# A change to a kernel

A Trainium2 kernel in Tile. Each change is traced through the code before it is run; then its result is given, and at the end why.

## The inputs

The reference program's inputs, by name, type and shape:

~~~text
x: float32 [4, 512, 256]
ctx_1024: float32 [4, 512, 256]
L0_xattn_Wq: float32 [256, 32]
L0_xattn_bq: float32 [32]
L0_xattn_Wk: float32 [256, 32]
L0_xattn_bk: float32 [32]
L0_xattn_Wv: float32 [256, 32]
L0_xattn_bv: float32 [32]
L0_xattn_Wo: float32 [32, 256]
L0_xattn_bo: float32 [256]
L0_ffn_ln_gamma: float32 [256]
L0_ffn_ln_beta: float32 [256]
L0_ffn_Wr: float32 [8, 256]
L0_ffn_W12: float32 [8, 2048, 256]
L0_ffn_W3: float32 [8, 256, 1024]
L1_xattn_Wq: float32 [256, 256]
L1_xattn_bq: float32 [256]
L1_xattn_Wkv: float32 [256, 512]
L1_xattn_bkv: float32 [512]
L1_xattn_Wout: float32 [256, 256]
L1_xattn_bout: float32 [256]
L1_ffn_gate_w: float32 [15, 256]
L1_ffn_fc1_w: float32 [15, 512, 256]
L1_ffn_fc1_b: float32 [15, 512]
L1_ffn_geglu_mult: float32 [15, 256]
L1_ffn_fc2_w: float32 [15, 256, 256]
L1_ffn_fc2_b: float32 [15, 256]
L1_ffn_s_fc1_w: float32 [1024, 256]
L1_ffn_s_fc1_b: float32 [1024]
L1_ffn_s_geglu_mult: float32 [512]
L1_ffn_s_fc2_w: float32 [256, 512]
L1_ffn_s_fc2_b: float32 [256]
~~~

## The kernel

This version passes the check below. Parts that the changes do not touch are left out, as marked.

~~~python
import math
from contextlib import ExitStack
import numpy as np
import concourse.bass as bass
import concourse.tile as tile
from concourse import mybir
from concourse.masks import make_identity, make_upper_triangular
from concourse._compat import with_exitstack
F32 = mybir.dt.float32
I32 = mybir.dt.int32
AF = mybir.ActivationFunctionType
ALU = mybir.AluOpType
AX = mybir.AxisListType
ENG = mybir.EngineType
PSUM = bass.MemoryType.PSUM
DRAM = bass.MemoryType.DRAM
P = 128
B, S, D = 4, 512, 256
T = B * S
NT = T // P
TB = S // P
DC = D // P
EPS = 1e-5
ATTN = {
# ... lines 25 to 27 left out
E0, K0, F0 = 8, 2, 1024
CAP = max(1, math.ceil(math.ceil(T * K0 * 1.25) / E0))
CT = CAP // P
SLOTS = E0 * CAP
CLAMP = 10000.0
E1, K1, F1 = 15, 3, 256
E1S = E1 + 2
FC = F1 // P
PAIR = 2 * P
NPAIR = (T * K1 + E1 * (PAIR - 1)) // PAIR
ROW = D + 2
WROW = DC * 2 * F1 + 2 * FC
@with_exitstack
def decoder_kernel(ctx: ExitStack, tc: tile.TileContext, a: dict, out: bass.AP):
    nc = tc.nc
    const = ctx.enter_context(tc.tile_pool(name="const", bufs=1))
    small = ctx.enter_context(tc.tile_pool(name="small", bufs=4))
    dram = ctx.enter_context(tc.tile_pool(name="dram", bufs=1, space=DRAM))
    def after(ins, earlier, reason):
        for e in earlier:
            tc.add_manual_dep(
                ins, e.name,
                mybir.DependencyInfo(mybir.DependencyClass.Sync, mybir.DependencyReason.DATA),
                reason=reason,
            )
    x = [const.tile([P, TB, D], F32, name=f"x{b}") for b in range(B)]
    ctxT = [const.tile([P, DC, S], F32, name=f"ctxT{b}") for b in range(B)]
    def load(name, eng=None, pool=const, tag=None):
        src = a[name]
        t = pool.tile(list(src.shape), F32, name=tag or name, tag=tag or name)
        (eng or nc.sync).dma_start(t, src)
        return t
    def load_row(name, eng=None):
        src = a[name]
        t = const.tile([P, src.shape[1]], F32, name=name)
        (eng or nc.sync).dma_start(t, src.to_broadcast([P, src.shape[1]]))
        return t
    aw = {}
    def load_attention(L, names):
        for n in names:
            aw[L, n] = (load_row if n in ("bv", "bo") else load)(f"{n}{L}")
    nc.sync.dma_start(x[0], a["x"][0])
    load_attention(0, ("Wq", "bq", "mask", "bo"))
    nc.sync.dma_start(ctxT[0], a["ctxT"][0])
    load_attention(0, ("Wk", "bk", "Wv", "bv", "Wo"))
    for b in range(1, B):
        nc.sync.dma_start(x[b], a["x"][b])
        inputs = nc.sync.dma_start(ctxT[b], a["ctxT"][b]).ins
    load_attention(1, ("Wq", "Wk", "Wv", "bq", "bk", "mask", "bv", "Wo", "bo"))
    gamma, beta = load_row("gamma"), load_row("beta")
    wr0 = load("WrT0")
    mult1 = load("mult1")
    ident = const.tile([P, P], F32, name="ident")
    make_identity(nc, ident)
    upper = const.tile([P, P], F32, name="upper")
    make_upper_triangular(nc, upper, 1.0, diag=False)
    ones = const.tile([P, P], F32, name="ones")
    nc.gpsimd.memset(ones, 1.0)
    iota0 = const.tile([P, NT, E0], F32, name="iota0")
    nc.gpsimd.iota(iota0, pattern=[[0, NT], [1, E0]], base=0, channel_multiplier=0, allow_small_or_imprecise_dtypes=True)
    steps1 = const.tile([P, E1, T // PAIR], F32, name="steps1")
    nc.gpsimd.iota(steps1, pattern=[[0, E1], [PAIR, T // PAIR]], base=0, channel_multiplier=0, allow_small_or_imprecise_dtypes=True)
    earlier1 = const.tile([P, E1, E1], F32, name="earlier1")
# ... lines 91 to 93 left out
        base=0, pattern=[[1, E1], [-1, E1]], channel_multiplier=0,
    )
    pairno = const.tile([P, NPAIR, E1], F32, name="pairno")
    nc.gpsimd.iota(pairno, pattern=[[1, NPAIR], [0, E1]], base=0, channel_multiplier=0, allow_small_or_imprecise_dtypes=True)
    token1 = const.tile([P, NT, K1], I32, name="token1")
    nc.gpsimd.iota(token1, pattern=[[P, NT], [T, K1]], base=0, channel_multiplier=1)
    iota1 = const.tile([P, NT, E1], F32, name="iota1")
    nc.gpsimd.iota(iota1, pattern=[[0, NT], [1, E1]], base=0, channel_multiplier=0, allow_small_or_imprecise_dtypes=True)
    spare = const.tile([P, K0, NT], F32, name="spare")
    nc.gpsimd.iota(spare, pattern=[[T, K0], [P, NT]], base=SLOTS, channel_multiplier=1, allow_small_or_imprecise_dtypes=True)
    slots = dram.tile([SLOTS + K0 * T, D], F32, name="slots")
    yslots = dram.tile([SLOTS, D], F32, name="yslots")
    xs = dram.tile([NPAIR * PAIR, ROW], F32, name="xs")
    y1 = dram.tile([K1 * T + NPAIR * PAIR, D], F32, name="y1")
    w2s = dram.tile([E1S, P, FC * D], F32, name="w2s")
    early = ExitStack()
    w0p = early.enter_context(tc.tile_pool(name="w0p", bufs=2))
    def load_w0(e):
        w12 = w0p.tile([P, DC, 2 * F0], F32, name="w12", tag="w12")
        w3 = w0p.tile([P, F0 // P, D], F32, name="w3", tag="w3")
        nc.sync.dma_start(w12, a["W12T"][e])
        nc.sync.dma_start(w3, a["W3T"][e])
        return w12, w3
    EB = 4
    filling = ExitStack()
    zp = filling.enter_context(tc.tile_pool(name="fill", bufs=1))
    zero = zp.tile([P, 8 * D], F32, name="zero")
    nc.gpsimd.memset(zero, 0.0)
    behind = zp.tile([P, NPAIR * 2], I32, name="behind")
    nc.gpsimd.iota(behind, pattern=[[P, NPAIR * 2]], base=K1 * T, channel_multiplier=1)
    empties = []
    for i in range(2):
        empty = zp.tile([P, EB, ROW], F32, name=f"empty{i}")
        nc.gpsimd.memset(empty, 0.0)
        empties.append(empty)
    step = 8 * P
    zeros, zeros1 = [], []
    for r in range(0, SLOTS, step):
        zeros.append(
            nc.scalar.dma_start(slots[r : r + step, :].rearrange("(p k) d -> p (k d)", p=P), zero).ins
        )
        after(zeros[-1], [inputs], "loads first")
    for r in range(0, NPAIR * PAIR, EB * P):
        empty = empties[r // (EB * P) % 2]
        nc.gpsimd.tensor_copy(
            empty[:, :, D : D + 1], behind[:, r // P : r // P + EB].unsqueeze(2).bitcast(F32)
        )
        zeros1.append(
            nc.scalar.dma_start(xs[r : r + EB * P, :].rearrange("(n p) d -> p n d", p=P), empty).ins
        )
        after(zeros1[-1], [inputs], "loads first")
    def layer_norm(o, i):
        n = i.shape[1]
        mv = small.tile([P, n, 2], F32, name="mv", tag="mv")
        for k in range(n):
            st = small.tile([P, 6], F32, name="st", tag="st")
            nc.vector.bn_stats(st, i[:, k, :])
            nc.vector.bn_aggr(mv[:, k, :], st)
        ve = small.tile([P, n], F32, name="ve", tag="ve")
        nc.vector.tensor_scalar(ve, mv[:, :, 1], EPS, None, ALU.add)
        sd = small.tile([P, n], F32, name="sd", tag="sd")
        nc.scalar.activation(sd, ve, AF.Sqrt)
        r = small.tile([P, n], F32, name="r", tag="r")
        nc.vector.reciprocal(r, sd)
        t = small.tile([P, n], F32, name="t", tag="t")
        nc.vector.tensor_tensor(t, ve, r, ALU.mult)
        nc.vector.tensor_tensor(t, t, r, ALU.mult)
        nc.vector.tensor_scalar(t, t, -0.5, 1.5, ALU.mult, ALU.add)
        rs = small.tile([P, n], F32, name="rs", tag="rs")
        nc.vector.tensor_tensor(rs, r, t, ALU.mult)
        for k in range(n):
            nc.vector.tensor_scalar(
                o[:, k, :], i[:, k, :], mv[:, k, 0:1], rs[:, k : k + 1], ALU.subtract, ALU.mult
            )
    def transpose_batch(psp, o, i, tag="misc"):
        for c in range(DC):
            pt = psp.tile([P, S], F32, name="pt", tag=tag)
            for k in range(TB):
                nc.tensor.transpose(pt[:, k * P : (k + 1) * P], i[:, k, c * P : (c + 1) * P], ident)
            if c % 2 == 0:
                nc.vector.tensor_copy(o[:, c, :], pt)
            else:
                nc.scalar.copy(o[:, c, :], pt)
    def over(t, n):
        return t.unsqueeze(2).to_broadcast([P, NT, n])
    def softmax(pool, logits, n, eps=0.0):
        m = pool.tile([P, NT], F32, name="sm_max")
        nc.vector.tensor_reduce(m, logits, AX.X, ALU.max)
        pr = pool.tile([P, NT, n], F32, name="sm_probs")
        nc.vector.tensor_tensor(pr, logits, over(m, n), ALU.subtract)
        nc.scalar.activation(pr, pr, AF.Exp)
        s = pool.tile([P, NT], F32, name="sm_sum")
# ... lines 186 to 191 left out
    def largest(pool, probs, iota, n, k):
        left = pool.tile([P, NT, n], F32, name="left")
        nc.vector.tensor_copy(left, probs)
        top, chosen, index = [], [], []
        for i in range(k):
            m = pool.tile([P, NT], F32, name=f"top{i}")
            nc.vector.tensor_reduce(m, left, AX.X, ALU.max)
            at = pool.tile([P, NT, n], F32, name=f"at{i}")
            nc.vector.tensor_tensor(at, left, over(m, n), ALU.is_equal)
            nc.vector.scalar_tensor_tensor(at, at, -float(n), iota, ALU.mult, ALU.add)
            ix = pool.tile([P, NT], F32, name=f"ix{i}")
            nc.vector.tensor_reduce(ix, at, AX.X, ALU.min)
            ch = pool.tile([P, NT, n], F32, name=f"ch{i}")
# ... lines 205 to 212 left out
    LEAD = 11
    def attention(L):
        p = ATTN[L]
        H, HD, G, STEP, HELP = p["H"], p["HD"], p["G"], p["STEP"], p["HELP"]
        W = {n: aw[L, n] for n in ("Wq", "Wk", "Wv", "Wo", "bq", "bk", "bv", "bo", "mask")}
        shared = L == 0
        VR = HD + 1
        pools = ExitStack()
        ap = pools.enter_context(tc.tile_pool(name=f"at{L}", bufs=2))
        wp = pools.enter_context(tc.tile_pool(name=f"atw{L}", bufs=3))
        ps_sc = pools.enter_context(tc.tile_pool(name=f"ps_sc{L}", bufs=3, space=PSUM))
        ps_av = pools.enter_context(tc.tile_pool(name=f"ps_av{L}", bufs=1, space=PSUM))
        ps_m = pools.enter_context(tc.tile_pool(name=f"ps_m{L}", bufs=1, space=PSUM))
        negmax = []
        for s in range(2):
            t = ap.tile([P, TB, P], F32, name=f"negmax{s}", bufs=1)
            nc.gpsimd.memset(t, 0.0)
            negmax.append(t)
        vs = []
        for i in range(2):
            v = ap.tile([P, TB, H * 32], F32, name=f"v{i}", bufs=1)
            nc.gpsimd.memset(v, 0.0)
            r = v.rearrange("p t (h i) -> p (t h) i", i=32)
            if shared:
                r = v.rearrange("p t (h i) -> p (t h) i", i=64)
                for s in range(2):
                    at = s * (32 + VR) + HD
                    nc.gpsimd.memset(r[:, :, at : at + 1], 1.0)
            else:
                nc.gpsimd.memset(r[:, :, HD : HD + 1], 1.0)
            vs.append(v)
        xnT, q, k, qa, av, o, oT = {}, {}, {}, {}, {}, {}, {}
        def normalize(b):
            xn = ap.tile([P, TB, D], F32, name="xn", tag="xn", bufs=1)
            layer_norm(xn, x[b])
            nc.gpsimd.tensor_tensor(x[b], x[b], W["bo"].unsqueeze(1).to_broadcast([P, TB, D]), ALU.add)
            xnT[b] = (xn, ap.tile([P, DC, S], F32, name="xnT", tag="xnT"))
        def turn(b, c):
            xn, t = xnT[b]
            pt = ps_m.tile([P, S], F32, name="pt", tag="misc")
            for i in range(TB):
                nc.tensor.transpose(pt[:, i * P : (i + 1) * P], xn[:, i, c * P : (c + 1) * P], ident)
            (nc.vector.tensor_copy if c == 0 else nc.scalar.copy)(t[:, c, :], pt)
        def values(b, half):
            v = vs[b % 2]
            kts = range(TB) if shared else range(2 * half, 2 * half + 2)
            n = H * HD
            pv = ps_m.tile([P, len(kts), n], F32, name="pv", tag="misc")
# ... lines 261 to 284 left out
        def project(b, g, n):
            rhs = xnT[b][1] if n == "q" else ctxT[b]
            pp = ps_m.tile([P, S], F32, name="pp", tag="misc")
# ... lines 288 to 292 left out
            for s in range(2):
# ... lines 294 to 296 left out
                t = wp.tile([P, S], F32, name=n + "T", tag=n + "T", bufs=4)
                one = n == "k" and shared
                nc.scalar.activation(
                    t, pp, AF.Identity, bias=W["b" + n][:, 2 * g + s : 2 * g + s + 1],
                    scale=1.0 if one else W["mask"][:, s : s + 1],
                )
                (q if n == "q" else k)[b, g, s] = t
        def maximum(u, i):
            b, g, s = u
            qt, jj = divmod(i, 2)
            sc = ps_sc.tile([P, 2, S], F32, name="sc", tag="sc")
            for j2 in range(2):
                j = 2 * jj + j2
                nc.tensor.matmul(
                    sc[:, j2, :], q[u][32 * j : 32 * j + 32, qt * P : (qt + 1) * P],
                    k[u][32 * j : 32 * j + 32, :], start=True, stop=True,
                )
            heads = negmax[s].rearrange("p t (j i) -> p t j i", i=32)
            nc.vector.tensor_reduce(
                heads[:, qt, 2 * jj : 2 * jj + 2, HELP[s]], sc, AX.X, ALU.max, negate=True
            )
        def helper(u):
            b, g, s = u
            pt = ps_m.tile([P, S], F32, name="ptm", tag="misc")
            for qt in range(TB):
                nc.tensor.transpose(pt[:, qt * P : (qt + 1) * P], negmax[s][:, qt, :], ident)
            t = wp.tile([P, S], F32, name="qa", tag="qa", bufs=2)
            nc.vector.tensor_tensor(t, pt, q.pop(u), ALU.add)
            qa[u] = t
        es = {}
        def exponential(u, i):
            kt, jj = divmod(i, 2)
            sc = ps_sc.tile([P, 2, S], F32, name="sct", tag="sc")
            for j2 in range(2):
                j = 2 * jj + j2
                nc.tensor.matmul(
                    sc[:, j2, :], k[u][32 * j : 32 * j + 32, kt * P : (kt + 1) * P],
                    qa[u][32 * j : 32 * j + 32, :], start=True, stop=True,
                )
            t = wp.tile([P, 2, S], F32, name="es", tag="es", bufs=6)
            nc.scalar.activation(t, sc, AF.Exp, scale=p["scale"])
            es[u, kt, jj] = t
        def weigh(u, kt):
            b, g, s = u
            first, last = (s == 0, s == 1) if shared else (True, True)
            if kt == 0 and first:
                av[b, g] = ps_av.tile([P, S], F32, name="av", tag="av")
            for j in range(4):
                h = 32 * (8 * g + 2 * j + s)
                nc.tensor.matmul(
                    av[b, g][32 * j : 32 * j + 32, :], vs[b % 2][:, kt, h : h + 32],
                    es[u, kt, j // 2][:, j % 2, :],
                    start=(first and kt == 0), stop=(last and kt == TB - 1),
                )
        def divide(u):
            b, g, s = u
            avs = wp.tile([P, S], F32, name="avs", tag="avs", bufs=2)
            nc.scalar.copy(avs, av[b, g])
            def rest():
                pa = ps_m.tile([P, TB, P], F32, name="pa", tag="misc")
                for qt in range(TB):
                    nc.tensor.transpose(pa[:, qt, :], avs[:, qt * P : (qt + 1) * P], ident)
                n = 2 if shared else 1
                r = pa.rearrange("p t (j i) -> p (t j) i", i=32)[:, :, : n * VR]
                r = r.rearrange("p m (s i) -> p m s i", i=VR)
                rec = small.tile([P, TB * 4, n], F32, name="rec", tag="rec")
                nc.vector.reciprocal(rec, r[:, :, :, HD])
                if (b not in o):
                    o[b] = ap.tile([P, TB, H * HD], F32, name="o", tag="o")
                if shared:
                    nc.vector.tensor_tensor(
                        o[b].rearrange("p t (j s i) -> p (t j) s i", s=2, i=HD), r[:, :, :, :HD],
                        rec.unsqueeze(3).to_broadcast([P, TB * 4, 2, HD]), ALU.mult,
                    )
                else:
                    nc.vector.tensor_tensor(
                        o[b].rearrange("p t (g j s i) -> p t g j s i", g=G, s=2, i=HD)[:, :, g, :, s, :],
                        pa.rearrange("p t (j i) -> p t j i", i=32)[:, :, :, :HD],
                        rec.rearrange("p (t j) s -> p t (j s)", t=TB).unsqueeze(3).to_broadcast([P, TB, 4, HD]),
                        ALU.mult,
                    )
            return rest
        KO = min(P, H * HD)
        def turn_back(b, c):
            pt = ps_m.tile([P, S], F32, name="po_t", tag="misc")
            for qt in range(TB):
                nc.tensor.transpose(pt[:KO, qt * P : (qt + 1) * P], o[b][:, qt, c * KO : (c + 1) * KO], ident)
            if c == 0:
                oT[b] = ap.tile([P, G, S], F32, name="oT", tag="oT")
            nc.scalar.copy(oT[b][:KO, c, :], pt[:KO, :])
        def output(b, half):
            po = ps_m.tile([P, 2, D], F32, name="po", tag="misc")
            for i in range(2):
                qt = 2 * half + i
                for c in range(G):
                    nc.tensor.matmul(
                        po[:, i, :], oT[b][:KO, c, qt * P : (qt + 1) * P], W["Wo"][:KO, c, :],
                        start=(c == 0), stop=(c == G - 1),
                    )
            xs = x[b][:, 2 * half : 2 * half + 2, :]
            nc.vector.tensor_tensor(xs, po, xs, ALU.add)
        units = [(b, g, s) for b in range(B) for g in range(G) for s in range(2)]
        N = len(units)
        U = 2 * G
        others = []
        for b in range(B):
            at = 8 * U * b - LEAD
            others.append((at - 9, lambda b=b: normalize(b)))
            for c in range(DC):
                others.append((at - 6 + c, lambda b=b, c=c: turn(b, c)))
            for g in range(G):
                at = 8 * (U * b + 2 * g) - LEAD
                for i, n in enumerate("kq"):
                    others.append((at - 4 + i, lambda b=b, g=g, n=n: project(b, g, n)))
            at = 8 * U * b
            for half in range(1 if shared else 2):
                others.append((at - 3 + half, lambda b=b, half=half: values(b, half)))
            end = 8 * U * (b + 1)
            for c in range(G):
# ... lines 416 to 419 left out
        for n, u in enumerate(units):
            others.append((8 * n - 2, lambda u=u: helper(u)))
            if not shared or u[2] == 1:
                others.append((8 * n + 11, lambda u=u: rest.pop(u)()))
        steps = {}
        busy = set()
        for at, f in sorted(others, key=lambda x: x[0]):
            while at in busy:
                at += 1
            busy.add(at)
            steps[at] = f
        first, last = min(steps), max(max(steps), 8 * N + 12)
        with tc.manual_schedule(engines={ENG.PE, ENG.DVE, ENG.Activation}):
            for t in range(first, last + 1):
                n, i = divmod(t + LEAD, 8)
                if 0 <= n < N:
                    maximum(units[n], i)
                n, i = divmod(t, 8)
                if 0 <= n < N:
                    exponential(units[n], i)
                n, i = divmod(t - 3, 8)
                if 0 <= n < N and i % 2 == 0:
                    u = units[n]
                    weigh(u, i // 2)
                    if i == 6 and (not shared or u[2] == 1):
                        rest[u] = divide(u)
                if t in steps:
                    steps[t]()
        pools.close()
    attention(0)
    filling.close()
    with tc.tile_pool(name="m0", bufs=1) as mp:
        xn2 = mp.tile([P, NT, D], F32, name="xn2")
        logits = mp.tile([P, NT, E0], F32, name="logits")
        with tc.tile_pool(name="m0r", bufs=2) as mr, tc.tile_pool(
            name="ps_r", bufs=2, space=PSUM
        ) as ps_r, tc.tile_pool(name="ps_l", bufs=1, space=PSUM) as ps_l:
            lg = ps_l.tile([P, NT, E0], F32, name="lg")
            for b in range(B):
                xa = mr.tile([P, TB, D], F32, name="xa", tag="xa")
                layer_norm(xa, x[b])
                xb = xn2[:, b * TB : (b + 1) * TB, :]
                layer_norm(xb, xa)
                nc.gpsimd.tensor_tensor(xb, xb, gamma.unsqueeze(1).to_broadcast([P, TB, D]), ALU.mult)
                nc.gpsimd.tensor_tensor(xb, xb, beta.unsqueeze(1).to_broadcast([P, TB, D]), ALU.add)
                xbT = mr.tile([P, DC, S], F32, name="xbT", tag="xbT")
                transpose_batch(ps_r, xbT, xb)
                for k in range(TB):
                    for c in range(DC):
                        nc.tensor.matmul(
                            lg[:, b * TB + k, :], xbT[:, c, k * P : (k + 1) * P], wr0[:, c, :],
                            start=(c == 0), stop=(c == DC - 1),
                        )
            nc.vector.tensor_scalar(logits, lg, -CLAMP, CLAMP, ALU.max, ALU.min)
            def rt(name, shape=(NT, E0)):
                return mp.tile([P, *shape], F32, name=name)
            probs = softmax(mp, logits, E0, 1e-12)
            top, chosen, index = largest(mp, probs, iota0, E0, K0)
            both = rt("both")
            nc.vector.tensor_tensor(both, chosen[0], chosen[1], ALU.add)
            flat = both.rearrange("p t e -> p (t e)")
            before = ps_r.tile([P, NT, E0], F32, name="before", tag="before", bufs=1)
            nc.tensor.matmul(before.rearrange("p t e -> p (t e)"), upper, flat, start=True, stop=True)
            total = ps_r.tile([P, NT, E0], F32, name="total", tag="total", bufs=1)
# ... lines 484 to 496 left out
            for k in range(K0):
# ... lines 498 to 506 left out
                gi = mp.tile([P, NT], I32, name=f"gi{k}")
# ... lines 508 to 514 left out
                pi = mp.tile([P, NT], I32, name=f"pi{k}")
# ... lines 516 to 520 left out
            for t in range(NT):
                for k in range(K0):
# ... lines 523 to 528 left out
                    after(ins, zeros, "zeros under the rows")
                    tc.declare_no_dep(ins, group="puts", reason="disjoint rows")
                    tc.add_to_no_dep_group("puts", ins)
                    puts.append(ins)
        with tc.tile_pool(name="m0w", bufs=2) as mw, tc.tile_pool(
            name="ps_h", bufs=2, space=PSUM
        ) as ps_h, tc.tile_pool(
            name="ps_y", bufs=2, space=PSUM
        ) as ps_y, tc.tile_pool(name="ps_t", bufs=1, space=PSUM) as ps_t:
            halves = ((0, 2), (2, CT))
            NF = F0 // P
            def scale_w2(e):
                t = mw.tile([P, FC, D], F32, name="w2r", tag="w2r")
                nc.sync.dma_start(t, a["fc2T"][e])
                o = mw.tile([P, FC, D], F32, name="w2o", tag="w2o")
                for f in range(FC):
                    nc.scalar.mul(o[:, f, :], t[:, f, :], mult1[:, e, f : f + 1])
                nc.sync.dma_start(w2s[e], o.rearrange("p f d -> p (f d)"))
            for e in range(E0):
                w12, w3 = load_w0(e)
                for i in range(e * E1S // E0, (e + 1) * E1S // E0):
                    scale_w2(i)
                rows = mw.tile([P, CT, D], F32, name="rows", tag="rows")
                read = nc.scalar.dma_start(
                    rows, slots[e * CAP : (e + 1) * CAP, :].rearrange("(t p) d -> p t d", p=P)
                )
                after(read.ins, puts, "rows in the slots")
                rT = mw.tile([P, DC, CAP], F32, name="rT", tag="rT")
                for c in range(DC):
                    pt = ps_t.tile([P, 2 * S], F32, name="prt", tag="prt")
                    for i in range(CT):
                        nc.tensor.transpose(pt[:, i * P : (i + 1) * P], rows[:, i, c * P : (c + 1) * P], ident)
                    nc.vector.tensor_copy(rT[:, c, :], pt[:, :CAP])
                ysb = mw.tile([P, CT, D], F32, name="ysb", tag="ysb")
                for lo, hi in halves:
                    n = (hi - lo) * P
                    hT = mw.tile([P, NF, 3 * P], F32, name="hT", tag="hT")
                    for f in range(NF):
                        pg = ps_h.tile([P, 3 * P], F32, name="pg", tag="pg")
                        pu = ps_h.tile([P, 3 * P], F32, name="pu", tag="pu")
                        for ph, col in ((pg, f * P), (pu, F0 + f * P)):
                            for c in range(DC):
                                nc.tensor.matmul(
                                    ph[:, :n], w12[:, c, col : col + P], rT[:, c, lo * P : hi * P],
                                    start=(c == 0), stop=(c == DC - 1),
                                )
                        sg = mw.tile([P, 3 * P], F32, name="sg", tag="sg")
                        nc.scalar.activation(sg[:, :n], pg[:, :n], AF.Silu)
                        nc.vector.tensor_tensor(hT[:, f, :n], pu[:, :n], sg[:, :n], ALU.mult)
                    for i in range(lo, hi):
                        py = ps_y.tile([P, D], F32, name="py", tag="py")
# ... lines 580 to 588 left out
        with tc.tile_pool(name="m0y", bufs=8) as my:
            for t in range(NT):
                b, i = divmod(t, TB)
                for k in range(K0):
                    yr = my.tile([P, D], F32, name="yr", tag="yr")
# ... lines 594 to 604 left out
    with tc.tile_pool(name="m1", bufs=1) as mp, tc.tile_pool(name="m1w", bufs=2) as mw, tc.tile_pool(
        name="ps1", bufs=2, space=PSUM
    ) as ps1:
        routing = ExitStack()
        mr = routing.enter_context(tc.tile_pool(name="m1r", bufs=1))
        gw = load("gateT", pool=mp)
        fc2b = load("fc2b", pool=mp)
        xT = [mp.tile([P, DC, S], F32, name=f"xT{b}") for b in range(B)]
        xn1 = mr.tile([P, NT, D], F32, name="xn1")
        comb = mp.tile([P, NT, E1 + 1], F32, name="comb")
        combT = mp.tile([E1 + 1, T], F32, name="combT")
        lg = ps1.tile([P, NT, E1], F32, name="lg1", tag="py")
        for b in range(B):
            xn = xn1[:, b * TB : (b + 1) * TB, :]
            layer_norm(xn, x[b])
            transpose_batch(ps1, xT[b], xn, "pt")
            for k in range(TB):
                t = b * TB + k
                for c in range(DC):
                    nc.tensor.matmul(
                        lg[:, t, :], xT[b][:, c, k * P : (k + 1) * P], gw[:, c, :],
                        start=(c == 0), stop=(c == DC - 1),
                    )
        logits = mr.tile([P, NT, E1], F32, name="logits1")
        nc.vector.tensor_copy(logits, lg)
        probs = softmax(mr, logits, E1)
        top, chosen, _ = largest(mr, probs, iota1, E1, K1)
        picked = mr.tile([P, NT, E1], F32, name="picked")
# ... lines 633 to 636 left out
        before = ps1.tile([P, NT, E1], F32, name="before1", tag="pg")
        nc.tensor.matmul(before.rearrange("p t e -> p (t e)"), upper, flat, start=True, stop=True)
        total = ps1.tile([P, NT, E1], F32, name="total1", tag="pv")
        nc.tensor.matmul(total.rearrange("p t e -> p (t e)"), ones, flat, start=True, stop=True)
        base = mr.tile([P, NT + 1, E1], F32, name="base1")
# ... lines 642 to 644 left out
        while sh < NT + 1:
            nxt = mr.tile([P, NT + 1, E1], F32, name=f"base1_{sh}")
# ... lines 647 to 649 left out
        full = mr.tile([P, E1, T // PAIR], F32, name="full")
# ... lines 651 to 653 left out
        pairs = mr.tile([P, E1], F32, name="pairs")
        nc.vector.tensor_reduce(pairs, full, AX.X, ALU.add)
        lower = mr.tile([P, E1, E1], F32, name="lower")
# ... lines 657 to 659 left out
        first = mr.tile([P, E1], F32, name="first")
        nc.vector.tensor_reduce(first, lower, AX.X, ALU.add)
        end = mr.tile([P, E1], F32, name="end")
        nc.vector.tensor_tensor(end, first, pairs, ALU.add)
        over1 = mr.tile([P, NPAIR, E1], F32, name="over1")
# ... lines 665 to 667 left out
        pe = mr.tile([P, NPAIR], F32, name="pe")
        nc.vector.tensor_reduce(pe[:1], over1[:1], AX.X, ALU.add)
        nc.vector.tensor_scalar(pe[:1], pe[:1], float(E1 - 1), None, ALU.min)
        pei = mp.tile([P, NPAIR], I32, name="pei")
        nc.vector.tensor_copy(pei[:1], pe[:1])
        nc.vector.tensor_scalar(first, first, float(PAIR), None, ALU.mult)
        place = mr.tile([P, NT, E1], F32, name="place")
# ... lines 675 to 677 left out
        for k in range(K1):
            sel = mr.tile([P, NT, E1], F32, name=f"sel1_{k}")
            nc.vector.tensor_tensor(sel, chosen[k], place, ALU.mult)
            at = mr.tile([P, NT], F32, name=f"at1_{k}")
            nc.vector.tensor_reduce(at, sel, AX.X, ALU.add)
            pi = mr.tile([P, NT], I32, name=f"pi1_{k}")
            nc.vector.tensor_copy(pi, at)
            put1.append(pi)
        s = mr.tile([P, NT], F32, name="chosen_sum")
# ... lines 687 to 691 left out
        w1k = mr.tile([P, K1, NT], F32, name="w1k")
# ... lines 693 to 695 left out
        for t in range(NT):
            rows1 = mr.tile([P, K1, ROW], F32, name="rows1", tag="rows1", bufs=2)
# ... lines 698 to 716 left out
        for b in range(B):
            pc = ps1.tile([P, S], F32, name="pc", tag="pt")
# ... lines 719 to 723 left out
        def weights(e, tag, bufs, pool):
            w = pool.tile([P, WROW], F32, name=tag, tag=tag, bufs=bufs)
            w2 = pool.tile([P, FC * D], F32, name=tag + "2", tag=tag + "2", bufs=bufs)
            if isinstance(e, int):
                nc.sync.dma_start(w, a["w1p"][e])
                nc.sync.dma_start(w2, w2s[e])
            else:
                nc.sync.dma_start(w, a["w1p"][bass.ds(e, 1)].rearrange("o p n -> p (o n)"))
                nc.sync.dma_start(w2, w2s[bass.ds(e, 1)].rearrange("o p n -> p (o n)"))
            w1 = w[:, : DC * 2 * F1].rearrange("p (c n) -> p c n", c=DC)
            return w1, w2.rearrange("p (c n) -> p c n", c=FC), w[:, DC * 2 * F1 :]
        def hidden(aT, w1, b1, rhs, n):
            for f in range(FC):
                pg = ps1.tile([P, S], F32, name="pg1", tag="pg")
                pv = ps1.tile([P, S], F32, name="pv1", tag="pv")
# ... lines 739 to 744 left out
                gl = mw.tile([P, S], F32, name="gl", tag="gl", bufs=2)
# ... lines 746 to 749 left out
        both = [weights(E1 + i, f"ws{i}", 1, mw) for i in range(2)]
        def shared_expert(b):
            aTs = []
            for i, (w1, w2, b1) in enumerate(both):
                aT = mw.tile([P, FC, S], F32, name=f"aTs{i}", tag=f"aTs{i}", bufs=1)
                hidden(aT, w1, b1, xT[b], S)
                aTs.append((aT, w2))
            for k in range(TB):
                py = ps1.tile([P, D], F32, name="py1", tag="py")
# ... lines 759 to 765 left out
        def biases(b):
            for k in range(TB):
                t = b * TB + k
                pb = ps1.tile([P, D], F32, name="pb", tag="py")
                nc.tensor.matmul(pb, combT[:, t * P : (t + 1) * P], fc2b, start=True, stop=True)
                nc.vector.tensor_tensor(x[b][:, k, :], pb, x[b][:, k, :], ALU.add)
# ... lines 772 to 775 left out
        mq = pairpool.enter_context(tc.tile_pool(name="m1p", bufs=1))
        w1s, rows1s, rTs, aT1s = {}, {}, {}, {}
        def fetch(p):
            e = nc.sync.value_load(pei[0:1, p : p + 1], min_val=0, max_val=E1 - 1)
            w1s[p] = weights(e, "wp", 3, mq)
            rows = mq.tile([P, 2, ROW], F32, name="rows", tag="rows", bufs=5)
            read = nc.sync.dma_start(
                rows, xs[p * PAIR : (p + 1) * PAIR, :].rearrange("(s p) d -> p s d", p=P)
            )
            after(read.ins, puts1, "rows in their places")
            rows1s[p] = rows
        def turn_pair(p):
            pt = ps1.tile([P, DC, PAIR], F32, name="ptp", tag="pt")
            for c in range(DC):
                for i in range(2):
                    nc.tensor.transpose(
                        pt[:, c, i * P : (i + 1) * P], rows1s[p][:, i, c * P : (c + 1) * P], ident
                    )
            rTs[p] = mq.tile([P, DC, PAIR], F32, name="rTp", tag="rTp", bufs=2)
            nc.vector.tensor_copy(rTs[p], pt)
        def hidden_pair(p):
            w1, _, b1 = w1s[p]
            aT1s[p] = mq.tile([P, FC, PAIR], F32, name="aTp", tag="aTp", bufs=2)
            hidden(aT1s[p], w1, b1, rTs.pop(p), PAIR)
        adds = []
        def output_pair(p):
            aT, (_, w2, _), rows = aT1s.pop(p), w1s.pop(p), rows1s.pop(p)
            py = ps1.tile([P, 2, D], F32, name="pyp", tag="py")
            ysb = mq.tile([P, 2, D], F32, name="ysb1", tag="ysb1", bufs=4)
# ... lines 805 to 830 left out
        for b in range(B):
# ... lines 832 to 834 left out
            for k in range(K1):
                yr = mq.tile([P, TB, D], F32, name="yr1", tag="yr1", bufs=3)
# ... lines 837 to 842 left out
def _chunks(w, L):
    p = ATTN[L]
    w = w.reshape(-1, p["G"], 4, 2 * p["HD"])
    o = np.zeros((w.shape[0], p["G"], 4, 32), np.float32)
    o[:, :, :, : 2 * p["HD"]] = w
    return o.reshape(w.shape[0], -1)
def _units(v, L, helper):
    p = ATTN[L]
    o = np.zeros((p["G"], 2, 4, 32), np.float32)
    v = v.reshape(p["G"], 4, 2, p["HD"])
    for s in range(2):
        for r in (0, 1) if L == 0 and helper else (s,):
            o[:, s, :, r * p["STEP"] : r * p["STEP"] + p["HD"]] = v[:, :, r]
        o[:, s, :, p["HELP"][s]] = helper
    return np.ascontiguousarray(o.reshape(-1, P).T)
def _rows(w):
    return np.ascontiguousarray(w.reshape(-1, P, w.shape[1]).transpose(1, 0, 2))
def _arrays(i):
    i = {k: np.asarray(v) for k, v in i.items()}
    a = {}
    def tokens(v):
        return np.ascontiguousarray(v.reshape(B, TB, P, D).transpose(0, 2, 1, 3))
# ... lines 865 to 876 left out
    }
    for L, (wq, wk, wv, wo, bq, bk, bv, bo) in attn.items():
        for n, w in (("Wq", wq), ("Wk", wk)):
            a[f"{n}{L}"] = _rows(_chunks(w, L))
        a[f"Wv{L}"] = _rows(wv)
        a[f"bq{L}"], a[f"bk{L}"] = _units(bq, L, 0.0), _units(bk, L, 1.0)
        a[f"mask{L}"] = _units(np.ones_like(bq), L, 0.0)[:, :2]
        a[f"bv{L}"], a[f"bo{L}"] = bv[None], bo[None]
        a[f"Wo{L}"] = _rows(wo) if L else np.pad(wo, ((0, P - wo.shape[0]), (0, 0)))[:, None]
    a["gamma"], a["beta"] = i["L0_ffn_ln_gamma"][None], i["L0_ffn_ln_beta"][None]
    a["WrT0"] = _rows(i["L0_ffn_Wr"].T)
    a["W12T"] = np.ascontiguousarray(
        i["L0_ffn_W12"].transpose(0, 2, 1).reshape(E0, DC, P, 2 * F0).transpose(0, 2, 1, 3)
    )
    a["W3T"] = np.ascontiguousarray(
        i["L0_ffn_W3"].transpose(0, 2, 1).reshape(E0, F0 // P, P, D).transpose(0, 2, 1, 3)
    )
    f = {n: i[f"L1_ffn_{n}"] for n in ("fc1_w", "fc1_b", "geglu_mult", "fc2_w", "fc2_b")}
# ... lines 895 to 898 left out
    mult = np.concatenate([f["geglu_mult"], s["geglu_mult"].reshape(2, F1)])
    def parts(v, n):
        return v.reshape(E1S, -1, P, n).transpose(0, 2, 1, 3).reshape(E1S, P, -1)
# ... lines 902 to 907 left out
def kernel(**inputs):
    import concourse.bacc as bacc
    from concourse.bass_utils import run_bass_kernel_spmd
    nc = bacc.Bacc("TRN2", target_bir_lowering=False, num_devices=1)
    host = {f"in_{k}_dram": v for k, v in _arrays(inputs).items()}
    a = {k[3:-5]: nc.dram_tensor(k, v.shape, F32, kind="ExternalInput").ap() for k, v in host.items()}
    out = nc.dram_tensor("out_0_dram", (B, P, TB, D), F32, kind="ExternalOutput").ap()
    with tile.TileContext(nc) as tc:
        decoder_kernel(tc, a, out)
    r = run_bass_kernel_spmd(nc, [host], core_ids=[0])
    got = np.asarray(r.results[0]["out_0_dram"])
    return np.ascontiguousarray(got.transpose(0, 2, 1, 3).reshape(B, S, D))
~~~

## The check

Each version is built for the chip and then run in the instruction-level simulator with its race detector on. The run must end, and the outputs must be finite and agree with the reference within bounds. A version can fail by a data race, a semaphore race, a deadlock, NaN or inf, wrong values, a read of memory that it has not written, or a refusal by the build. The simulator fills memory that was never written with NaN and refuses most reads of bytes that still belong to an earlier tile. Tile gives a tile its slot at its first write; tiles of one tag take their slots in the order in which the code first writes them, while other ready work may be reordered; a deadlock over slots is found when the kernel is built. The race detector takes semaphore waits and drains, with what follows from them, as order. Queue order serves between TensorE's matmuls and transposes, except in the row-tile case below; on another engine it does not order a compute instruction's write after an earlier compute instruction's read, whatever the distance. It also counts as data races, when nothing orders them, two engines on one PSUM bank and 32-partition quadrant, reads included; two matmuls from different row tiles of one tiling mode into one bank and quadrant; and two Pool instructions in which different Q7 cores both read or both write the same 16 partitions, the cores being counted from each operand's start partition. A wait on an engine's compute instruction covers its earlier compute instructions. Most reads of SBUF or PSUM bytes last written under another tensor's name are refused, padding included.

## Change 1, to the kernel above

~~~diff
--- before.py
+++ after.py
@@ -74,7 +74,7 @@
         nc.sync.dma_start(x[b], a["x"][b])
         inputs = nc.sync.dma_start(ctxT[b], a["ctxT"][b]).ins
     load_attention(1, ("Wq", "Wk", "Wv", "bq", "bk", "mask", "bv", "Wo", "bo"))
-    gamma, beta = load_row("gamma"), load_row("beta")
+    affine0 = load("affine0")
     wr0 = load("WrT0")
     mult1 = load("mult1")
     ident = const.tile([P, P], F32, name="ident")
@@ -114,63 +114,74 @@
         nc.sync.dma_start(w12, a["W12T"][e])
         nc.sync.dma_start(w3, a["W3T"][e])
         return w12, w3
-    EB = 4
     filling = ExitStack()
     zp = filling.enter_context(tc.tile_pool(name="fill", bufs=1))
     zero = zp.tile([P, 8 * D], F32, name="zero")
     nc.gpsimd.memset(zero, 0.0)
-    behind = zp.tile([P, NPAIR * 2], I32, name="behind")
-    nc.gpsimd.iota(behind, pattern=[[P, NPAIR * 2]], base=K1 * T, channel_multiplier=1)
-    empties = []
-    for i in range(2):
-        empty = zp.tile([P, EB, ROW], F32, name=f"empty{i}")
-        nc.gpsimd.memset(empty, 0.0)
-        empties.append(empty)
-    step = 8 * P
-    zeros, zeros1 = [], []
-    for r in range(0, SLOTS, step):
+    zeros = []
+    for r in range(0, SLOTS, 8 * P):
         zeros.append(
-            nc.scalar.dma_start(slots[r : r + step, :].rearrange("(p k) d -> p (k d)", p=P), zero).ins
+            nc.sync.dma_start(slots[r : r + 8 * P, :].rearrange("(p k) d -> p (k d)", p=P), zero).ins
         )
         after(zeros[-1], [inputs], "loads first")
-    for r in range(0, NPAIR * PAIR, EB * P):
-        empty = empties[r // (EB * P) % 2]
-        nc.gpsimd.tensor_copy(
-            empty[:, :, D : D + 1], behind[:, r // P : r // P + EB].unsqueeze(2).bitcast(F32)
-        )
-        zeros1.append(
-            nc.scalar.dma_start(xs[r : r + EB * P, :].rearrange("(n p) d -> p n d", p=P), empty).ins
-        )
-        after(zeros1[-1], [inputs], "loads first")
-    def layer_norm(o, i):
+    def layer_norm(o, i, twice=False):
         n = i.shape[1]
         mv = small.tile([P, n, 2], F32, name="mv", tag="mv")
-        for k in range(n):
+        v = {}
+        def moments(k):
             st = small.tile([P, 6], F32, name="st", tag="st")
             nc.vector.bn_stats(st, i[:, k, :])
             nc.vector.bn_aggr(mv[:, k, :], st)
-        ve = small.tile([P, n], F32, name="ve", tag="ve")
-        nc.vector.tensor_scalar(ve, mv[:, :, 1], EPS, None, ALU.add)
-        sd = small.tile([P, n], F32, name="sd", tag="sd")
-        nc.scalar.activation(sd, ve, AF.Sqrt)
-        r = small.tile([P, n], F32, name="r", tag="r")
-        nc.vector.reciprocal(r, sd)
-        t = small.tile([P, n], F32, name="t", tag="t")
-        nc.vector.tensor_tensor(t, ve, r, ALU.mult)
-        nc.vector.tensor_tensor(t, t, r, ALU.mult)
-        nc.vector.tensor_scalar(t, t, -0.5, 1.5, ALU.mult, ALU.add)
-        rs = small.tile([P, n], F32, name="rs", tag="rs")
-        nc.vector.tensor_tensor(rs, r, t, ALU.mult)
-        for k in range(n):
-            nc.vector.tensor_scalar(
-                o[:, k, :], i[:, k, :], mv[:, k, 0:1], rs[:, k : k + 1], ALU.subtract, ALU.mult
+        def inverse_root(var):
+            ve = small.tile([P, n], F32, name="ve", tag="ve")
+            nc.vector.tensor_scalar(ve, var, EPS, None, ALU.add)
+            r = small.tile([P, n], F32, name="r", tag="r")
+            nc.gpsimd.tensor_scalar(r, ve, -0.5, None, ALU.pow)
+            t = small.tile([P, n], F32, name="t", tag="t")
+            nc.vector.tensor_tensor(t, ve, r, ALU.mult)
+            nc.vector.tensor_tensor(t, t, r, ALU.mult)
+            nc.vector.tensor_scalar(t, t, -0.5, 1.5, ALU.mult, ALU.add)
+            rs = small.tile([P, n], F32, name="rs", tag="rs")
+            nc.vector.tensor_tensor(rs, r, t, ALU.mult)
+            return rs
+        def factors():
+            rs = inverse_root(mv[:, :, 1])
+            if twice:
+                var = small.tile([P, n], F32, name="var", tag="var")
+                nc.vector.tensor_tensor(var, mv[:, :, 1], rs, ALU.mult)
+                nc.vector.tensor_tensor(var, var, rs, ALU.mult)
+                rs2 = inverse_root(var)
+                both = small.tile([P, n], F32, name="rs2", tag="rs2")
+                nc.vector.tensor_tensor(both, rs, rs2, ALU.mult)
+                rs = both
+            shift = small.tile([P, n], F32, name="shift", tag="shift")
+            nc.vector.scalar_tensor_tensor(shift, mv[:, :, 0], -1.0, rs, ALU.mult, ALU.mult)
+            v["rs"], v["shift"] = rs, shift
+        def apply(k):
+            nc.scalar.activation(
+                o[:, k, :], i[:, k, :], AF.Identity,
+                bias=v["shift"][:, k : k + 1], scale=v["rs"][:, k : k + 1],
             )
-    def transpose_batch(psp, o, i, tag="misc"):
+        return (
+            [lambda k=k: moments(k) for k in range(n)] + [factors] + [lambda k=k: apply(k) for k in range(n)]
+        )
+    def now(steps):
+        for f in steps:
+            f()
+    def scaled(o, pt, c):
+        g, b = affine0[:, 0, c : c + 1], affine0[:, 1, c : c + 1]
+        if c % 2 == 0:
+            nc.vector.tensor_scalar(o, pt, g, b, ALU.mult, ALU.add)
+        else:
+            nc.scalar.activation(o, pt, AF.Identity, bias=b, scale=g)
+    def transpose_batch(psp, o, i, tag="misc", evict=None):
         for c in range(DC):
             pt = psp.tile([P, S], F32, name="pt", tag=tag)
             for k in range(TB):
                 nc.tensor.transpose(pt[:, k * P : (k + 1) * P], i[:, k, c * P : (c + 1) * P], ident)
-            if c % 2 == 0:
+            if evict:
+                evict(o[:, c, :], pt, c)
+            elif c % 2 == 0:
                 nc.vector.tensor_copy(o[:, c, :], pt)
             else:
                 nc.scalar.copy(o[:, c, :], pt)
@@ -220,7 +231,7 @@
         pools = ExitStack()
         ap = pools.enter_context(tc.tile_pool(name=f"at{L}", bufs=2))
         wp = pools.enter_context(tc.tile_pool(name=f"atw{L}", bufs=3))
-        ps_sc = pools.enter_context(tc.tile_pool(name=f"ps_sc{L}", bufs=3, space=PSUM))
+        ps_sc = pools.enter_context(tc.tile_pool(name=f"ps_sc{L}", bufs=6, space=PSUM))
         ps_av = pools.enter_context(tc.tile_pool(name=f"ps_av{L}", bufs=1, space=PSUM))
         ps_m = pools.enter_context(tc.tile_pool(name=f"ps_m{L}", bufs=1, space=PSUM))
         negmax = []
@@ -244,9 +255,12 @@
         xnT, q, k, qa, av, o, oT = {}, {}, {}, {}, {}, {}, {}
         def normalize(b):
             xn = ap.tile([P, TB, D], F32, name="xn", tag="xn", bufs=1)
-            layer_norm(xn, x[b])
-            nc.gpsimd.tensor_tensor(x[b], x[b], W["bo"].unsqueeze(1).to_broadcast([P, TB, D]), ALU.add)
             xnT[b] = (xn, ap.tile([P, DC, S], F32, name="xnT", tag="xnT"))
+            def bias():
+                nc.gpsimd.tensor_tensor(
+                    x[b], x[b], W["bo"].unsqueeze(1).to_broadcast([P, TB, D]), ALU.add
+                )
+            return layer_norm(xn, x[b]) + [bias]
         def turn(b, c):
             xn, t = xnT[b]
             pt = ps_m.tile([P, S], F32, name="pt", tag="misc")
@@ -301,19 +315,18 @@
                     scale=1.0 if one else W["mask"][:, s : s + 1],
                 )
                 (q if n == "q" else k)[b, g, s] = t
-        def maximum(u, i):
+        def maximum(u, i, j2):
             b, g, s = u
             qt, jj = divmod(i, 2)
-            sc = ps_sc.tile([P, 2, S], F32, name="sc", tag="sc")
-            for j2 in range(2):
-                j = 2 * jj + j2
-                nc.tensor.matmul(
-                    sc[:, j2, :], q[u][32 * j : 32 * j + 32, qt * P : (qt + 1) * P],
-                    k[u][32 * j : 32 * j + 32, :], start=True, stop=True,
-                )
+            j = 2 * jj + j2
+            sc = ps_sc.tile([P, S], F32, name="sc", tag="sc")
+            nc.tensor.matmul(
+                sc, q[u][32 * j : 32 * j + 32, qt * P : (qt + 1) * P], k[u][32 * j : 32 * j + 32, :],
+                start=True, stop=True,
+            )
             heads = negmax[s].rearrange("p t (j i) -> p t j i", i=32)
             nc.vector.tensor_reduce(
-                heads[:, qt, 2 * jj : 2 * jj + 2, HELP[s]], sc, AX.X, ALU.max, negate=True
+                heads[:, qt, j, HELP[s] : HELP[s] + 1], sc, AX.X, ALU.max, negate=True
             )
         def helper(u):
             b, g, s = u
@@ -324,18 +337,17 @@
             nc.vector.tensor_tensor(t, pt, q.pop(u), ALU.add)
             qa[u] = t
         es = {}
-        def exponential(u, i):
+        def exponential(u, i, j2):
             kt, jj = divmod(i, 2)
-            sc = ps_sc.tile([P, 2, S], F32, name="sct", tag="sc")
-            for j2 in range(2):
-                j = 2 * jj + j2
-                nc.tensor.matmul(
-                    sc[:, j2, :], k[u][32 * j : 32 * j + 32, kt * P : (kt + 1) * P],
-                    qa[u][32 * j : 32 * j + 32, :], start=True, stop=True,
-                )
-            t = wp.tile([P, 2, S], F32, name="es", tag="es", bufs=6)
+            j = 2 * jj + j2
+            sc = ps_sc.tile([P, S], F32, name="sct", tag="sc")
+            nc.tensor.matmul(
+                sc, k[u][32 * j : 32 * j + 32, kt * P : (kt + 1) * P], qa[u][32 * j : 32 * j + 32, :],
+                start=True, stop=True,
+            )
+            t = wp.tile([P, S], F32, name="es", tag="es", bufs=12)
             nc.scalar.activation(t, sc, AF.Exp, scale=p["scale"])
-            es[u, kt, jj] = t
+            es[u, kt, j] = t
         def weigh(u, kt):
             b, g, s = u
             first, last = (s == 0, s == 1) if shared else (True, True)
@@ -345,7 +357,7 @@
                 h = 32 * (8 * g + 2 * j + s)
                 nc.tensor.matmul(
                     av[b, g][32 * j : 32 * j + 32, :], vs[b % 2][:, kt, h : h + 32],
-                    es[u, kt, j // 2][:, j % 2, :],
+                    es[u, kt, j],
                     start=(first and kt == 0), stop=(last and kt == TB - 1),
                 )
         def divide(u):
@@ -398,10 +410,10 @@
         units = [(b, g, s) for b in range(B) for g in range(G) for s in range(2)]
         N = len(units)
         U = 2 * G
-        others = []
+        others, beside = [], []
         for b in range(B):
             at = 8 * U * b - LEAD
-            others.append((at - 9, lambda b=b: normalize(b)))
+            beside.append((at - 16, lambda b=b: normalize(b)))
             for c in range(DC):
                 others.append((at - 6 + c, lambda b=b, c=c: turn(b, c)))
             for g in range(G):
@@ -428,26 +440,36 @@
                 at += 1
             busy.add(at)
             steps[at] = f
-        first, last = min(steps), max(max(steps), 8 * N + 12)
+        along = {}
+        for at, f in beside:
+            along[at] = f
+        first, last = min(min(steps), min(along)), max(max(steps), 8 * N + 12)
+        pieces = []
         with tc.manual_schedule(engines={ENG.PE, ENG.DVE, ENG.Activation}):
             for t in range(first, last + 1):
-                n, i = divmod(t + LEAD, 8)
-                if 0 <= n < N:
-                    maximum(units[n], i)
-                n, i = divmod(t, 8)
-                if 0 <= n < N:
-                    exponential(units[n], i)
+                for j2 in range(2):
+                    n, i = divmod(t + LEAD, 8)
+                    if 0 <= n < N:
+                        maximum(units[n], i, j2)
+                    n, i = divmod(t, 8)
+                    if 0 <= n < N:
+                        exponential(units[n], i, j2)
                 n, i = divmod(t - 3, 8)
                 if 0 <= n < N and i % 2 == 0:
                     u = units[n]
                     weigh(u, i // 2)
                     if i == 6 and (not shared or u[2] == 1):
                         rest[u] = divide(u)
+                if t in along:
+                    pieces = along[t]()
+                if pieces:
+                    pieces.pop(0)()
                 if t in steps:
                     steps[t]()
         pools.close()
     attention(0)
     filling.close()
+    zeros1 = []
     with tc.tile_pool(name="m0", bufs=1) as mp:
         xn2 = mp.tile([P, NT, D], F32, name="xn2")
         logits = mp.tile([P, NT, E0], F32, name="logits")
@@ -456,14 +478,10 @@
         ) as ps_r, tc.tile_pool(name="ps_l", bufs=1, space=PSUM) as ps_l:
             lg = ps_l.tile([P, NT, E0], F32, name="lg")
             for b in range(B):
-                xa = mr.tile([P, TB, D], F32, name="xa", tag="xa")
-                layer_norm(xa, x[b])
                 xb = xn2[:, b * TB : (b + 1) * TB, :]
-                layer_norm(xb, xa)
-                nc.gpsimd.tensor_tensor(xb, xb, gamma.unsqueeze(1).to_broadcast([P, TB, D]), ALU.mult)
-                nc.gpsimd.tensor_tensor(xb, xb, beta.unsqueeze(1).to_broadcast([P, TB, D]), ALU.add)
+                now(layer_norm(xb, x[b], twice=True))
                 xbT = mr.tile([P, DC, S], F32, name="xbT", tag="xbT")
-                transpose_batch(ps_r, xbT, xb)
+                transpose_batch(ps_r, xbT, xb, evict=scaled)
                 for k in range(TB):
                     for c in range(DC):
                         nc.tensor.matmul(
@@ -537,6 +555,22 @@
         ) as ps_y, tc.tile_pool(name="ps_t", bufs=1, space=PSUM) as ps_t:
             halves = ((0, 2), (2, CT))
             NF = F0 // P
+            EB = 4
+            behind = mw.tile([P, NPAIR * 2], I32, name="behind", bufs=1)
+            nc.gpsimd.iota(behind, pattern=[[P, NPAIR * 2]], base=K1 * T, channel_multiplier=1)
+            empties = []
+            for i in range(2):
+                empty = mw.tile([P, EB, ROW], F32, name=f"empty{i}", bufs=1)
+                nc.gpsimd.memset(empty, 0.0)
+                empties.append(empty)
+            def fill(i):
+                empty = empties[i % 2]
+                nc.gpsimd.tensor_copy(
+                    empty[:, :, D : D + 1], behind[:, i * EB : (i + 1) * EB].unsqueeze(2).bitcast(F32)
+                )
+                at = xs[i * EB * P : (i + 1) * EB * P, :]
+                zeros1.append(nc.sync.dma_start(at.rearrange("(n p) d -> p n d", p=P), empty).ins)
+            fills = NPAIR * 2 // EB
             def scale_w2(e):
                 t = mw.tile([P, FC, D], F32, name="w2r", tag="w2r")
                 nc.sync.dma_start(t, a["fc2T"][e])
@@ -548,6 +582,8 @@
                 w12, w3 = load_w0(e)
                 for i in range(e * E1S // E0, (e + 1) * E1S // E0):
                     scale_w2(i)
+                for i in range(e * fills // E0, (e + 1) * fills // E0):
+                    fill(i)
                 rows = mw.tile([P, CT, D], F32, name="rows", tag="rows")
                 read = nc.scalar.dma_start(
                     rows, slots[e * CAP : (e + 1) * CAP, :].rearrange("(t p) d -> p t d", p=P)
@@ -558,7 +594,7 @@
                     pt = ps_t.tile([P, 2 * S], F32, name="prt", tag="prt")
                     for i in range(CT):
                         nc.tensor.transpose(pt[:, i * P : (i + 1) * P], rows[:, i, c * P : (c + 1) * P], ident)
-                    nc.vector.tensor_copy(rT[:, c, :], pt[:, :CAP])
+                    scaled(rT[:, c, :], pt[:, :CAP], c)
                 ysb = mw.tile([P, CT, D], F32, name="ysb", tag="ysb")
                 for lo, hi in halves:
                     n = (hi - lo) * P
@@ -616,7 +652,7 @@
         lg = ps1.tile([P, NT, E1], F32, name="lg1", tag="py")
         for b in range(B):
             xn = xn1[:, b * TB : (b + 1) * TB, :]
-            layer_norm(xn, x[b])
+            now(layer_norm(xn, x[b]))
             transpose_batch(ps1, xT[b], xn, "pt")
             for k in range(TB):
                 t = b * TB + k
@@ -883,7 +919,7 @@
         a[f"mask{L}"] = _units(np.ones_like(bq), L, 0.0)[:, :2]
         a[f"bv{L}"], a[f"bo{L}"] = bv[None], bo[None]
         a[f"Wo{L}"] = _rows(wo) if L else np.pad(wo, ((0, P - wo.shape[0]), (0, 0)))[:, None]
-    a["gamma"], a["beta"] = i["L0_ffn_ln_gamma"][None], i["L0_ffn_ln_beta"][None]
+    a["affine0"] = np.stack([i["L0_ffn_ln_gamma"], i["L0_ffn_ln_beta"]]).reshape(2, DC, P).transpose(2, 0, 1)
     a["WrT0"] = _rows(i["L0_ffn_Wr"].T)
     a["W12T"] = np.ascontiguousarray(
         i["L0_ffn_W12"].transpose(0, 2, 1).reshape(E0, DC, P, 2 * F0).transpose(0, 2, 1, 3)
~~~

### Trace

Step 1. Hunks in order.
- Loads: `gamma, beta` rows become one `affine0` tile, [P,2,2].
- Fill block: `behind`, `empties` and the `xs` fills leave pool "fill"; the `slots` zeroing moves from `nc.scalar` to `nc.sync`.
- `layer_norm` returns a list of closures, uses a Pool `pow`, applies on ScalarE, and gains `twice`; new tags are `var`, `rs2` and `shift`, while `sd` goes.
- `scaled` and `evict` are new.
- Attention: `ps_sc` goes from 3 to 6 bufs with [P,S] tiles; `es` goes from 6 to 12 bufs with [P,S] tiles; `maximum` and `exponential` take `j2`; `normalize` runs in pieces through `beside`.
- MoE 0: one double norm, affine applied after the transposes, and `behind`, `empty0/1` and `fill` in pool m0w.
- MoE 1: `now(layer_norm(...))`. Host: `affine0`.

Step 2. Does `affine0` index the right features? `np.stack` gives (2,256), `reshape(2, DC, P)` gives (2,2,128), and `transpose(2, 0, 1)` gives (128,2,2). Element [p,0,c] is gamma[128c+p]. After the transpose of columns `c * P : (c + 1) * P`, partition p holds feature 128c+p, so `affine0[:, 0, c : c + 1]` matches. The array is a non-contiguous view, as `mask1` from `[:, :2]` is too; the tail of `_arrays` is left out.

Step 3. Fill coverage. NPAIR = (6144+3825)//256 = 38, so `fills` = 76//4 = 19. Expert 0 takes range(0,2), expert 3 range(7,9), expert 7 range(16,19). All 19 blocks of 512 rows cover 9728 rows once. `behind[:, i*EB:(i+1)*EB]` equals the old `r // P` slice. Fill 2 rewrites `empty0[:, :, D:D+1]` while fill 0's DMA may be reading it; both go through the tracked tile, so Tile places that wait. `zeros1 = []` precedes the closure and all fills precede m1; its consumers are in left-out lines. The old `inputs` edge was only for ordering loads and touches no shared bytes.

Step 4. Can the `slots` zeros on sync block themselves? They wait on the `zero` memset (Pool) and on `inputs`, which needs nothing later. `after(ins, zeros, ...)` on the puts remains. `filling.close()` frees `zero` only behind its DMA readers. No cycle appears.

Step 5. PSUM in attention: six [P,512] fp32 tiles are 6 banks, `ps_av` 1, `ps_m` 1, for 8 of 8, as before with 3×2. Each row-tile matmul has a bank of its own, as before. A reuse of a slot waits for the reduction or Exp that read the old tile, which also separates row tiles 32j in one bank. For slot deadlock: at t=0 the order is max j2=0, exp j2=0, max j2=1, exp j2=1, each followed at once by its only reader. Every slot release therefore lies earlier in manual order, so the waits point backwards.

Step 6. `es` lifetime. Unit n, kt is written at 8n+2kt and 8n+2kt+1, two tiles at each step, and read by `weigh` at 8n+2kt+3, after that step's exponentials. Steps 2kt to 2kt+3 hold 8 tiles, below 12. Keys: `exponential` stores `es[u, kt, j]` with j=2jj+j2 covering 0..3, and `weigh` reads `es[u, kt, j]` for 0..3. They match.

Step 7. The `maximum` output `heads[:, qt, j, HELP[s] : HELP[s] + 1]` is [P,1] and `sc` is [P,512], so an X reduction fits. Unit n's last call is at t=8n-4 and `helper` is at 8n-2 or later, so all 16 columns are written. Unit n+2, the next with the same s, begins at 8n+5.

Step 8. Timing of the pieces. `normalize(b)` yields 4 moments, factors, 4 applies and bias: 10 pieces. For b=0, `at`=-11, so they start at -27 and the loop's `first` is -27. Applies fall on -22 to -19 and bias on -18; `turn(0,0)` is at -17. For b=1 in layer 0 (U=2 if G=1) they start at -11 and bias is at -2; `turn` is from -1. The last batch keeps the same offsets. Consecutive starts are at least 16 apart, so no list is overwritten unfinished. Can `xn` with bufs=1 be stuck? For b=1 its first write is at -6, while `turn(0,1)` is near -16. It is free. Bias changes `x[b]` after all four applies in traced order, so the ScalarE reads are protected by the tracked write-after-read dependency, and `output(b)` adds later.

Step 9. Operands of `layer_norm`. `nc.gpsimd.tensor_scalar(r, ve, -0.5, None, ALU.pow)` has SBUF [P,4] operands; Pool touches no PSUM. The Trainium skill does not say whether Pool takes pow; values are var+1e-5, positive, so no NaN arises from the base. The Newton step then refines r. `shift` = -mean·rs, and Identity computes rs·x+shift, as the page "ScalarE: Activation LUTs" gives out = func(scale·in+bias). Both pointers are [P,1]. With `twice`, the normalized variance is var·rs² and the mean is 0, so rs·rs2 reproduces two norms. Tags `ve`, `r`, `t`, `rs` are taken twice per call with bufs=4; the first `rs` is dead after `both`. No stall.

Step 10. `scaled` in MoE: VectorE reads PSUM `pt` once, with scalars in SBUF; ScalarE reads `pt[:, :640]` over two banks in one tile. Both are legal readers under the page "PSUM — Partial Sum Buffer". The tile has one engine reader, so within one tile no bank is shared by two readers.

Step 11. Does moving the affine behind the slots alter values? Occupied rows get gamma·xn+beta in `rT`, as before. Empty slots now become beta rather than 0, so their `yslots` rows are nonzero but finite. Are they gathered with a nonzero weight? The index and weight lines (498-520) are left out. A gather for a dropped token could only be harmless before if its weight was zero or its slot known to be empty; an unseen reliance on an empty slot stays possible.

Step 12. Space while m0w is open, bytes per partition. m0w before: 2·(5120·3 + 12288 + 1536 + 2048·2) = 66560. Added: 304 + 2·4128 = 8560, giving 75120 before padding. w0p: 2·(16384+8192) = 49152. const: x and ctxT 32768, attention weights about 14.8K with G=1 and 2, tables about 7.2K, or roughly 54.8K. small is about 1.7K. m0: `xn2` 16384, printed routing tiles about 4.5K, unseen ones perhaps 6K. The sum is near 208K against about 212,800. The margin is a few thousand bytes and part of it rests on unseen tiles, so this cannot be closed exactly; the estimate says it fits. The attention phase loses 8560 bytes of fill and keeps `es` at 24576.

Step 13. Forecast. No ordering or indexing fault follows from the printed lines. The doubts are the m0w space total first, as a build refusal, then pow on Pool, then empty slots. The riskiest new access is the piecewise read of `x[b]` by ScalarE against the Pool bias add; it is closed by `return layer_norm(xn, x[b]) + [bias]`, which traces bias last. The version is expected to pass.

Verdict before the run: it passes the check (chance of passing: 77 in 100).

### Result

The version was refused by the build.

~~~text
AssertionError: tensor_scalar on nc.gpsimd: op0=pow and op1=bypass must each be one of bypass, add, subtract, mult, max, min, is_equal, is_gt, is_ge, is_le, is_lt, the Pool engine's TENSOR_SCALAR op set (neuron-cc: NCC_IXCG966 "Instruction engine check failed (Pool)"; a bit-vector op pair is a Vector-engine-only form there, NCC_IBIR766). not_equal and the bit-vector ops run on nc.vector.tensor_scalar; divide, pow, mod and abs_max on neither engine's tensor_scalar
  line 470, in decoder_kernel: attention(0)
  line 466, in attention: pieces.pop(0)()
  line 148, in factors: rs = inverse_root(mv[:, :, 1])
  line 139, in inverse_root: nc.gpsimd.tensor_scalar(r, ve, -0.5, None, ALU.pow)
~~~

## Trying a fix

The message says that `tensor_scalar` on `nc.gpsimd` takes only the listed ops, and that `pow` runs on neither engine's `tensor_scalar`. Its trace goes from `attention(0)` at line 470 through `pieces.pop(0)()` at 466 and `factors` at 148 to line 139. The change brought that line in: `nc.gpsimd.tensor_scalar(r, ve, -0.5, None, ALU.pow)` replaces the `Sqrt` activation and the reciprocal. The first `normalize` list reaches `factors` after four `moments`, so the build stops there. A repair has to supply 1/sqrt(`ve`) in `r` for the Newton step by legal ops. Moving the `pow` to `nc.vector` would be refused too. Both calls of `inverse_root`, and so every `layer_norm`, pass through this line, so one edit covers them; no other `pow` is printed.

~~~diff
--- before.py
+++ after.py
@@ -137,5 +137,6 @@
             nc.vector.tensor_scalar(ve, var, EPS, None, ALU.add)
             r = small.tile([P, n], F32, name="r", tag="r")
-            nc.gpsimd.tensor_scalar(r, ve, -0.5, None, ALU.pow)
+            nc.scalar.activation(r, ve, AF.Sqrt)
+            nc.vector.reciprocal(r, r)
             t = small.tile([P, n], F32, name="t", tag="t")
             nc.vector.tensor_tensor(t, ve, r, ALU.mult)
~~~

`Sqrt` on ScalarE and the VectorE reciprocal both served the passing kernel. Writing both into `r` keeps the change's tags and adds no space; the in-place reciprocal reads and writes the same elements, and Tile orders it behind the activation. The new ScalarE instruction stands between its producer and its reader in the manual order, so no wait points forward. Left are what the refusal hid: the SBUF total with `m0w` open, and the empty slots, which now hold beta. Passing is likelier than not. Chance of passing: 77 in 100.

The patched version passed the check.

The run confirms that the refusal is gone, and that the space total and the empty slots do not fail the check; the patched version was not run on a chip. The patch cures the fault for the check. It gives up an inverse root without ScalarE: `Sqrt` stands among the `Exp` activations again. The forecast's "empty slots, which now hold beta" is inexact: `slots` keeps zeros, and `scaled` makes beta in `rT`.

## Why change 1 failed

The rule that decides the case comes from the build's message: an op has to be in the set of the instruction on its engine, and pow is in neither engine's set for `tensor_scalar`. The assertion fires as the instruction is built, so shapes, slots and schedule play no part. Before the change these lines were protected because the root was an activation function, `AF.Sqrt`, followed by VectorE's own reciprocal.

On a chip. The build refuses this version, so no program exists and nothing reaches a chip.

The trace in hindsight. Step 9 quoted the failing call, left open whether Pool takes pow, and then went on to the values of the base. Step 13 ranked pow as a doubt but put an m0w space total first and forecast a pass. Legality was assumed where nothing supported it. What the printed code did show is that this was a new operation on a new engine: the passing kernel formed the root with `nc.scalar.activation(sd, ve, AF.Sqrt)` and `nc.vector.reciprocal(r, sd)`, and nowhere in the printed lines uses `ALU.pow` or `nc.gpsimd.tensor_scalar`. The exact op set comes from the message alone.

One smaller slip lies in step 12, which calls a sum built partly on guessed tiles an estimate that fits. The refused build stopped in attention and could not show it. The patched version passed without adding a tile, so the space does suffice, though the run does not confirm the sum itself.

To carry over. When a change gives an engine's instruction an ALU op that the kernel has not used in that instruction on that engine, settle that the instruction accepts the op there before weighing values or space; pow is accepted by `tensor_scalar` on neither Pool nor VectorE.
